# Graph convolution then eight-head graph attention, with layer normalisation and residuals

A Trainium2 kernel in Tile, and a series of changes to it. Each change is traced through the code, then its result is given.

The kernel works through 128 graphs in 32 groups of four; a prologue folds the weights into `wts`, `wqk` and `fpb_bc` and starts the first groups, then a loop runs 44 slots per group. In each slot PE issues one `aggregate` of the current unit or one `multiply` of the unit before it (none before the very first unit), and `PLAN` adds work for the groups from one behind to four ahead. DVE adds masks, takes maxima and turns 32×32 blocks, ACT applies the layer normalisation, `Exp` and `Sigmoid`, Pool does scalings and residual adds, and DMAs move data in, out and between partition blocks of the attention tiles. SBUF is shared by long-lived pools and the `setup` pool on one side, with `turning` and later `attnT` on the right; PSUM has six slots of tag `m` and two accumulators. `tc.manual_schedule` names all five engines, so each queue follows the code's order, and dependencies between queues and releases of slots are tracked by Tile.

## The reference

~~~python
import numpy as np
import jax
import jax.numpy as jnp
def _softmax(x, axis=-1):
    return jax.nn.softmax(x, axis=axis)
def _gelu(x):
    return jax.nn.gelu(x, approximate=True)
def _silu(x):
    return jax.nn.silu(x)
def _sigmoid(x):
    return jax.nn.sigmoid(x)
def _layernorm(x, axis=-1, eps=1e-5):
    m = jnp.mean(x, axis=axis, keepdims=True)
    v = jnp.var(x, axis=axis, keepdims=True)
    return (x - m) / jnp.sqrt(v + eps)
def _scatter_add(tgt, idx, src, axis=0):
    return tgt.at[idx].add(src)
def _segment_sum(src, seg, n):
    return jax.ops.segment_sum(src, seg, n)
kernel_name = 'mk_adj_preln_d2_adj_256_6af9d3'
def setup_inputs(seed: int = 0):
    np.random.seed(seed)
    _w = jnp.asarray
    def _rec_inputs():
        import jax
        import jax.numpy as jnp
        _gk = jax.random.key(seed)
        x = -0.0002928 + 1 * jax.random.normal(jax.random.fold_in(_gk, 1), (128, 128, 256), jnp.float32)
        _a = jax.random.bernoulli(jax.random.fold_in(_gk, 2), 0.03125, (128, 128, 128))
        _a = jnp.logical_or(_a, jnp.swapaxes(_a, -1, -2))
        _a = jnp.logical_or(_a, jnp.eye(128, dtype=bool))
        _af = _a.astype(jnp.float32)
        _af = _af * jax.random.uniform(jax.random.fold_in(_gk, 3), (128, 128, 128), jnp.float32, 0.05, 1)
        adj = _af
        return x, adj
    x, adj = _rec_inputs()
    def _L0_gnn_setup():
        import jax, jax.numpy as jnp
        import numpy as np
        key = jax.random.key(seed)
        k1, k2, k3, k4 = jax.random.split(key, 4)
        B, N, F_in, F_out = (8, 2048, 256, 256)
        x = jax.random.normal(k1, (B, N, F_in), dtype=jnp.float32)
        adj = jax.random.uniform(k2, (B, N, N), dtype=jnp.float32)
        stdv = 1.0 / np.sqrt(F_out)
        weight = jax.random.uniform(k3, (F_in, F_out), dtype=jnp.float32, minval=-stdv, maxval=stdv)
        bias = jax.random.uniform(k4, (F_out,), dtype=jnp.float32, minval=-stdv, maxval=stdv)
        return {'x': x, 'adj': adj, 'weight': weight, 'bias': bias}
    _L0_gnn_all = _L0_gnn_setup()
    _L0_gnn_in = {k: v for k, v in _L0_gnn_all.items() if k in ('weight', 'bias', )}
    del _L0_gnn_all
    def _L1_gnn_setup():
        import jax, jax.numpy as jnp
        import numpy as np
        DIM = 256
        HEADS = 8
        BS = 8
        N = 1024
        NEG = -1000000000.0
        key = jax.random.key(seed)
        ks = jax.random.split(key, 8)
        feats = jax.random.normal(ks[0], (BS, N, DIM), dtype=jnp.float32)
        adj_mat = (jax.random.uniform(ks[1], (BS, N, N)) < 0.1).astype(jnp.float32)
        s = 1.0 / np.sqrt(DIM)
        fc_w = jax.random.normal(ks[2], (DIM, DIM * HEADS), dtype=jnp.float32) * s
        fc_b = jnp.zeros((DIM * HEADS,), dtype=jnp.float32)
        q_w = jax.random.normal(ks[3], (DIM, 1), dtype=jnp.float32) * s
        q_b = jnp.zeros((1,), dtype=jnp.float32)
        k_w = jax.random.normal(ks[4], (DIM, 1), dtype=jnp.float32) * s
        k_b = jnp.zeros((1,), dtype=jnp.float32)
        fp_w = jax.random.normal(ks[5], (DIM * HEADS, DIM), dtype=jnp.float32) * (1.0 / np.sqrt(DIM * HEADS))
        fp_b = jnp.zeros((DIM,), dtype=jnp.float32)
        return {'feats': feats, 'adj_mat': adj_mat, 'fc_w': fc_w, 'fc_b': fc_b, 'q_w': q_w, 'q_b': q_b, 'k_w': k_w, 'k_b': k_b, 'fp_w': fp_w, 'fp_b': fp_b}
    _L1_gnn_all = _L1_gnn_setup()
    _L1_gnn_in = {k: v for k, v in _L1_gnn_all.items() if k in ('fc_w', 'fc_b', 'q_w', 'q_b', 'k_w', 'k_b', 'fp_w', 'fp_b', )}
    del _L1_gnn_all
    return {
        "x": x,
        "adj": adj,
        "L0_gnn_weight": _L0_gnn_in["weight"],
        "L0_gnn_bias": _L0_gnn_in["bias"],
        "L1_gnn_fc_w": _L1_gnn_in["fc_w"],
        "L1_gnn_fc_b": _L1_gnn_in["fc_b"],
        "L1_gnn_q_w": _L1_gnn_in["q_w"],
        "L1_gnn_q_b": _L1_gnn_in["q_b"],
        "L1_gnn_k_w": _L1_gnn_in["k_w"],
        "L1_gnn_k_b": _L1_gnn_in["k_b"],
        "L1_gnn_fp_w": _L1_gnn_in["fp_w"],
        "L1_gnn_fp_b": _L1_gnn_in["fp_b"],
    }
def reference(x, adj, L0_gnn_weight, L0_gnn_bias, L1_gnn_fc_w, L1_gnn_fc_b, L1_gnn_q_w, L1_gnn_q_b, L1_gnn_k_w, L1_gnn_k_b, L1_gnn_fp_w, L1_gnn_fp_b):
    import jax
    import jax.numpy as jnp
    def _L0_gnn_ref(x, adj, weight, bias):
        import jax, jax.numpy as jnp
        import numpy as np
        support = jnp.einsum('bni,io->bno', x, weight)
        out = jnp.einsum('bnm,bmo->bno', adj, support)
        return out + bias
    def _L1_gnn_ref(feats, adj_mat, fc_w, fc_b, q_w, q_b, k_w, k_b, fp_w, fp_b):
        import jax, jax.numpy as jnp
        import numpy as np
        DIM = 256
        HEADS = 8
        BS = 8
        N = 1024
        NEG = -1000000000.0
        bs, n, dim = feats.shape
        feat_proj = (feats @ fc_w + fc_b).reshape(bs, n, HEADS, dim).transpose(0, 2, 1, 3)
        q = feat_proj @ q_w + q_b
        k = feat_proj @ k_w + k_b
        logits = q + jnp.swapaxes(k, -1, -2)
        masked = logits + (1.0 - adj_mat[:, None]) * NEG
        masked = jax.nn.leaky_relu(masked, negative_slope=0.01)
        attn = jax.nn.softmax(masked, axis=-1)
        out = attn @ feat_proj
        out = out.transpose(0, 2, 1, 3).reshape(bs, n, HEADS * dim)
        out = out @ fp_w + fp_b + feats
        return jax.nn.sigmoid(out)
    h = jnp.maximum(_layernorm(x, axis=-1), 0.0)
    x = x + _L0_gnn_ref(h, adj, L0_gnn_weight, L0_gnn_bias)
    h = jnp.maximum(_layernorm(x, axis=-1), 0.0)
    x = x + _L1_gnn_ref(h, adj, L1_gnn_fc_w, L1_gnn_fc_b, L1_gnn_q_w, L1_gnn_q_b, L1_gnn_k_w, L1_gnn_k_b, L1_gnn_fp_w, L1_gnn_fp_b)
    return x
_drawn_inputs = setup_inputs
def setup_inputs(seed=0):
    import zlib
    import numpy as np
    out = dict(_drawn_inputs(seed))
    spreads = {'L1_gnn_fc_b': (0.0, 0.661), 'L1_gnn_fp_b': (0.0, 0.646)}
    factors = {'L0_gnn_bias': 2.747}
    for name, (base, spread) in spreads.items():
        noise = np.random.default_rng([zlib.crc32(name.encode()), seed]).standard_normal(out[name].shape)
        drawn = base * np.exp(spread * noise) if base else spread * noise
        out[name] = jnp.asarray(drawn.astype(out[name].dtype))
    for name, factor in factors.items():
        out[name] = (out[name] * factor).astype(out[name].dtype)
    return out
~~~

## The kernel

This version passes the check below.

~~~python
from contextlib import ExitStack
import concourse.bass as bass
import concourse.tile as tile
from concourse import mybir
from concourse.bass import ts
from concourse.masks import make_identity
from concourse._compat import with_exitstack
FP = mybir.dt.float32
AF = mybir.ActivationFunctionType
ALU = mybir.AluOpType
AX = mybir.AxisListType
PSUM = bass.MemoryType.PSUM
P = 128
D = 256
NC = D // P
H = 8
HD = H * D
GB = 4
Q = 32
NB = P // Q
NEG = -1000000000.0
EPS = 1e-5
@with_exitstack
def gnn_then_gat_kernel(
    ctx: ExitStack,
    tc: tile.TileContext,
    x: bass.AP,
    adj: bass.AP,
    w0: bass.AP,
    b0: bass.AP,
    fc_w: bass.AP,
    fc_b: bass.AP,
    q_w: bass.AP,
    q_b: bass.AP,
    k_w: bass.AP,
    k_b: bass.AP,
    fp_w: bass.AP,
    fp_b: bass.AP,
    out: bass.AP,
):
    nc = tc.nc
    NG = x.shape[0] // GB
    const = ctx.enter_context(tc.tile_pool(name="const", bufs=1))
    io = ctx.enter_context(tc.tile_pool(name="io", bufs=2))
    ident = const.tile([P, P], FP, name="ident")
    make_identity(nc, ident)
    eps = const.tile([P, 1], FP, name="eps")
    nc.vector.memset(eps, EPS)
    gp = ctx.enter_context(tc.tile_pool(name="group", bufs=2))
    at = ctx.enter_context(tc.tile_pool(name="attention", bufs=2))
    small = ctx.enter_context(tc.tile_pool(name="small", bufs=3))
    ps_m = ctx.enter_context(tc.tile_pool(name="ps_m", bufs=6, space=PSUM))
    ps_o = ctx.enter_context(tc.tile_pool(name="ps_o", bufs=1, space=PSUM))
    def load(g):
        xg = io.tile([P, GB, D], FP, name="xg", tag="xg")
        nc.sync.dma_start(xg, x[ts(g, GB)].rearrange("b n d -> n b d"))
        ag = io.tile([P, GB, P], FP, name="ag", tag="ag")
        nc.sync.dma_start(ag, adj[ts(g, GB)].rearrange("b n m -> n b m"))
        return xg, ag
    first = load(0)
    w0_sb = const.tile([P, NC, D], FP, name="w0_sb")
    nc.sync.dma_start(w0_sb, w0.rearrange("(c p) o -> p c o", p=P))
    b0_bc = const.tile([P, D], FP, name="b0_bc")
    nc.sync.dma_start(b0_bc, b0.partition_broadcast(P))
    fpb_bc = const.tile([P, D], FP, name="fpb_bc")
    wts = const.tile([P, 7, H, P], FP, name="wts")
    wt = [wts[:, m] for m in range(7)]
    wqk = const.tile([P, NC, Q], FP, name="wqk")
    nc.gpsimd.memset(wqk, 0.0)
    mq = const.tile([P, 1], FP, name="mq")
    mk = const.tile([P, 1], FP, name="mk")
    lb = const.tile([P, 1], FP, name="lb")
    rb = const.tile([P, 1], FP, name="rb")
    heads = const.tile([P, H], FP, name="heads")
    setup = ExitStack()
    sp = setup.enter_context(tc.tile_pool(name="setup", bufs=1))
    turning = ExitStack()
    tp_ = turning.enter_context(tc.tile_pool(name="turning", bufs=1, side="right"))
    NK = HD // P
    ROWS = NK + 2 * NC
    rows_in = sp.tile([ROWS, P], FP, name="rows_in")
    nc.sync.dma_start(rows_in[0:NK], fc_b.rearrange("(k p) -> k p", p=P))
    nc.sync.dma_start(rows_in[NK : NK + NC], q_w.rearrange("(c p) o -> c (p o)", p=P))
    nc.sync.dma_start(rows_in[NK + NC : ROWS], k_w.rearrange("(c p) o -> c (p o)", p=P))
    fcw = tp_.tile([P, NC, HD], FP, name="fcw")
    for c in range(NC):
        nc.sync.dma_start(fcw[:, c], fc_w[ts(c, P)])
    fpw = sp.tile([P, NK, D], FP, name="fpw")
    qkb = sp.tile([P, 2], FP, name="qkb")
    def more_loads():
        nc.sync.dma_start(fpw, fp_w.rearrange("(k p) o -> p k o", p=P))
        nc.sync.dma_start(qkb[:, 0:1], q_b.partition_broadcast(P))
        nc.sync.dma_start(qkb[:, 1:2], k_b.partition_broadcast(P))
        nc.sync.dma_start(fpb_bc, fp_b.partition_broadcast(P))
    fcwT = sp.tile([P, NK, D], FP, name="fcwT")
    cols = sp.tile([P, ROWS], FP, name="cols")
    ones = sp.tile([P, P], FP, name="ones")
    nc.gpsimd.memset(ones, 1.0)
    fcb_qk = sp.tile([P, NC, NB, Q], FP, name="fcb_qk")
    nc.gpsimd.memset(fcb_qk, 0.0)
    def setup_rows():
        cp = ps_m.tile([P, ROWS], FP, name="cp", tag="m")
        nc.tensor.transpose(cp, rows_in, ident[0:ROWS, 0:ROWS])
        nc.vector.tensor_copy(cols, cp)
        for two in range(2):
            for c in range(NC):
                nc.gpsimd.tensor_tensor(
                    fcb_qk[:, c, :, two * H : two * H + H],
                    cols[:, 0:NK].rearrange("p (h c) -> p c h", c=NC)[:, c]
                    .unsqueeze(1)
                    .to_broadcast([P, NB, H]),
                    cols[:, NK + two * NC + c : NK + two * NC + c + 1]
                    .unsqueeze(2)
                    .to_broadcast([P, NB, H]),
                    ALU.mult,
                )
        rows = sp.tile([P, Q], FP, name="rows")
        nc.vector.tensor_reduce(
            rows, ident.rearrange("p (g r) -> p r g", r=Q), AX.X, ALU.add
        )
        nc.vector.tensor_reduce(mq, rows[:, 0:H], AX.X, ALU.add)
        nc.vector.tensor_reduce(mk, rows[:, H : 2 * H], AX.X, ALU.add)
        nc.vector.tensor_tensor(heads, rows[:, 0:H], rows[:, H : 2 * H], ALU.add)
    def setup_turn(c):
        for k4 in range(NK // 4):
            tp = ps_m.tile([P, 4, P], FP, name="tp", tag="m")
            for kk in range(4):
                nc.tensor.transpose(tp[:, kk, :], fcw[:, c, ts(4 * k4 + kk, P)], ident)
            copy = nc.vector.tensor_copy if k4 % 2 else nc.scalar.copy
            copy(fcwT[:, ts(k4, 4), ts(c, P)], tp)
    def setup_wqk(c):
        qk_cols = cols[:, NK:ROWS].rearrange("p (two c) -> p c two", two=2)
        wp = ps_m.tile([P, H, 2], FP, name="wp", tag="m")
        for h in range(H):
            for kk in range(NC):
                nc.tensor.matmul(
                    wp[:, h, :],
                    lhsT=fcwT[:, NC * h + kk, ts(c, P)],
                    rhs=qk_cols[:, kk, :],
                    start=(kk == 0),
                    stop=(kk == NC - 1),
                )
        nc.vector.tensor_copy(
            wqk[:, c, 0 : 2 * H].rearrange("p (two h) -> p two h", two=2),
            wp.rearrange("p h two -> p two h"),
        )
    def setup_weights(h, c, on_dve):
        to = (slice(0, 5, 4), slice(1, 3))
        mp = ps_m.tile([P, D], FP, name="mp", tag="m")
        for kk in range(NC):
            nc.tensor.matmul(
                mp,
                lhsT=fcwT[:, NC * h + kk, ts(c, P)],
                rhs=fpw[:, NC * h + kk, :],
                start=(kk == 0),
                stop=(kk == NC - 1),
            )
        copy = nc.vector.tensor_copy if on_dve else nc.scalar.copy
        copy(wts[:, to[c], h, :], mp.rearrange("p (o c) -> p o c", c=P))
    def setup_bias():
        bp = ps_m.tile([P, 1], FP, name="bp", tag="m")
        for kk in range(NC):
            nc.tensor.matmul(
                bp,
                lhsT=fcb_qk[:, kk].rearrange("p g r -> p (g r)"),
                rhs=ones[:, 0:1],
                start=(kk == 0),
                stop=(kk == NC - 1),
            )
        bias = sp.tile([P, 1], FP, name="bias")
        both = sp.tile([P, 1], FP, name="both")
        nc.vector.scalar_tensor_tensor(both, mq, qkb[:, 0:1], bp, ALU.mult, ALU.add)
        nc.vector.scalar_tensor_tensor(bias, mk, qkb[:, 1:2], both, ALU.mult, ALU.add)
        nc.vector.scalar_tensor_tensor(lb, bias, mq, mk, ALU.mult, ALU.add)
        nc.vector.scalar_tensor_tensor(rb, bias, mk, mq, ALU.mult, ALU.add)
    NV = NK - 4
    fb = sp.tile([P, D], FP, name="fb")
    fb2 = sp.tile([P, NK - NV, D], FP, name="fb2")
    def setup_fb(k):
        col = cols[:, k : k + 1]
        if k == 0:
            nc.vector.tensor_scalar(fb, fpw[:, k], col, None, ALU.mult)
        else:
            nc.vector.scalar_tensor_tensor(fb, fpw[:, k], col, fb, ALU.mult, ALU.add)
    def setup_fb2():
        n = NK - NV
        nc.gpsimd.tensor_tensor(
            fb2, fpw[:, NV:NK], cols[:, NV:NK].unsqueeze(2).to_broadcast([P, n, D]), ALU.mult
        )
        while n > 1:
            n //= 2
            nc.gpsimd.tensor_tensor(fb2[:, 0:n], fb2[:, 0:n], fb2[:, n : 2 * n], ALU.add)
    def setup_fpb():
        bp = ps_m.tile([P, D], FP, name="fb_ps", tag="m")
        nc.tensor.matmul(bp, lhsT=ones, rhs=fb, start=True, stop=False)
        nc.tensor.matmul(bp, lhsT=ones, rhs=fb2[:, 0], start=False, stop=True)
        nc.vector.tensor_tensor(fpb_bc, bp, fpb_bc, ALU.add)
    def setup_sums(half):
        hs = ts(half, H // 2)
        nc.gpsimd.tensor_tensor(wt[6][:, hs], wt[2][:, hs], wt[4][:, hs], ALU.subtract)
        nc.vector.tensor_tensor(wt[4][:, hs], wt[4][:, hs], wt[0][:, hs], ALU.subtract)
        nc.vector.tensor_tensor(wt[5][:, hs], wt[2][:, hs], wt[4][:, hs], ALU.subtract)
        nc.gpsimd.tensor_tensor(wt[3][:, hs], wt[1][:, hs], wt[5][:, hs], ALU.subtract)
    def stats(s, key, src, b0):
        if b0 == 0:
            s[key] = small.tile([P, GB, 2], FP, name="mv", tag="mv")
        st = small.tile([P, 2, 6], FP, name="st", tag="st")
        for b in range(2):
            nc.vector.bn_stats(st[:, b, :], src[:, b0 + b, :])
            nc.vector.bn_aggr(s[key][:, b0 + b, :], st[:, b, :])
    def scale(s, key):
        rstd = small.tile([P, GB], FP, name="rstd", tag="rstd")
        nc.scalar.activation(rstd, s[key][:, :, 1], AF.Sqrt, bias=eps)
        nc.vector.reciprocal(rstd, rstd)
        nb = small.tile([P, GB], FP, name="nb", tag="nb")
        nc.vector.scalar_tensor_tensor(nb, s[key][:, :, 0], -1.0, rstd, ALU.mult, ALU.mult)
        s[key, "by"] = (rstd, nb)
    def apply(s, key, src, dst, b0):
        rstd, nb = s[key, "by"]
        for b in range(b0, b0 + 2):
            nc.scalar.activation(
                dst[:, b, :], src[:, b, :], AF.Relu,
                bias=nb[:, b : b + 1], scale=rstd[:, b : b + 1],
            )
    def begin(s):
        s["xg"], s["ag"] = load(s["g"]) if s["g"] else first
    def n1_stats(s, half):
        stats(s, "n1", s["xg"], 2 * half)
    def n1_scale(s):
        scale(s, "n1")
    def n1_apply(s, half):
        if half == 0:
            s["h"] = gp.tile([P, GB, D], FP, name="h", tag="h", bufs=1)
        apply(s, "n1", s["xg"], s["h"], 2 * half)
    def add_b0(s):
        nc.gpsimd.tensor_tensor(
            s["xg"], s["xg"], b0_bc.unsqueeze(1).to_broadcast([P, GB, D]), ALU.add
        )
    def make_mask(s):
        s["mask"] = gp.tile([P, GB, P], FP, name="mask", tag="mask")
        nc.gpsimd.tensor_scalar(s["mask"], s["ag"], -1.0, -NEG, ALU.add, ALU.mult)
    def turn_adj(s):
        tp = ps_m.tile([P, GB, P], FP, name="adj_ps", tag="m")
        for b in range(GB):
            nc.tensor.transpose(tp[:, b, :], s["ag"][:, b, :], ident)
        s["adjT"] = gp.tile([P, GB, P], FP, name="adjT", tag="adjT", bufs=1)
        nc.scalar.copy(s["adjT"], tp)
    def first_a(s, b2):
        if b2 == 0:
            s["ahT"] = gp.tile([P, GB, NC, P], FP, name="ahT", tag="ahT", bufs=1)
        pp = ps_m.tile([P, 2, NC, P], FP, name="ah_ps", tag="m")
        for bb in range(2):
            b = 2 * b2 + bb
            for c in range(NC):
                nc.tensor.matmul(
                    pp[:, bb, c, :],
                    lhsT=s["h"][:, b, ts(c, P)],
                    rhs=s["adjT"][:, b, :],
                    start=True,
                    stop=True,
                )
        nc.scalar.copy(s["ahT"][:, ts(b2, 2)], pp)
    def first_b(s, b2):
        if b2 == 0:
            s["x1"] = gp.tile([P, GB, D], FP, name="x1", tag="x1", bufs=4)
        op = ps_m.tile([P, 2, D], FP, name="x1_ps", tag="m")
        for bb in range(2):
            for c in range(NC):
                nc.tensor.matmul(
                    op[:, bb, :],
                    lhsT=s["ahT"][:, 2 * b2 + bb, c, :],
                    rhs=w0_sb[:, c, :],
                    start=(c == 0),
                    stop=(c == NC - 1),
                )
        nc.vector.tensor_tensor(
            s["x1"][:, ts(b2, 2), :], op, s["xg"][:, ts(b2, 2), :], ALU.add
        )
    def n2_stats(s, half):
        stats(s, "n2", s["x1"], 2 * half)
    def n2_scale(s):
        scale(s, "n2")
    def n2_apply(s, half):
        if half == 0:
            s["h2"] = gp.tile([P, GB, D], FP, name="h2", tag="h2", bufs=3)
        apply(s, "n2", s["x1"], s["h2"], 2 * half)
    def turn_h2(s, b2):
        if b2 == 0:
            s["h2T"] = gp.tile([P, GB, NC, P], FP, name="h2T", tag="h2T", bufs=1)
        tp = ps_m.tile([P, 2, NC, P], FP, name="h2T_ps", tag="m")
        for bb in range(2):
            for c in range(NC):
                nc.tensor.transpose(
                    tp[:, bb, c, :], s["h2"][:, 2 * b2 + bb, ts(c, P)], ident
                )
        nc.scalar.copy(s["h2T"][:, ts(b2, 2)], tp)
    def make_qk(s):
        qk = ps_m.tile([P, P], FP, name="qk_ps", tag="m")
        for b in range(GB):
            for c in range(NC):
                nc.tensor.matmul(
                    qk[ts(b, Q), :],
                    lhsT=wqk[:, c, :],
                    rhs=s["h2T"][:, b, c, :],
                    start=(c == 0),
                    stop=(c == NC - 1),
                )
        s["left"] = gp.tile([P, P], FP, name="left", tag="left")
        nc.vector.tensor_scalar(s["left"], qk, mq, lb, ALU.mult, ALU.add)
        kr = small.tile([P, P], FP, name="kr", tag="kr")
        nc.vector.tensor_scalar(kr, qk, mk, rb, ALU.mult, ALU.add)
        s["right"] = gp.tile([P, NB, H, Q], FP, name="right", tag="right", bufs=1)
        nc.gpsimd.tensor_tensor(
            s["right"],
            heads.unsqueeze(1).unsqueeze(3).to_broadcast([P, NB, H, Q]),
            kr.rearrange("p (j c) -> p j c", c=Q).unsqueeze(2).to_broadcast([P, NB, H, Q]),
            ALU.mult,
        )
    def logits(s, half, bs=range(GB)):
        js = ts(half, NB // 2)
        for b in bs:
            lp = ps_m.tile([P, NB // 2, H, Q], FP, name="logits", tag="m")
            s["l", half, b] = lp
            nc.tensor.matmul(
                lp,
                lhsT=s["left"][ts(b, Q), :],
                rhs=s["right"][ts(b, Q), js],
                start=True,
                stop=True,
            )
    def masked(s, half, bs=range(GB)):
        js = ts(half, NB // 2)
        for b in bs:
            if half == 0 and b % 2 == 0:
                s["a", b // 2] = at.tile([P, NB, 2, H, Q], FP, name="attn", tag="attn", bufs=3)
            nc.vector.tensor_tensor(
                s["a", b // 2][:, js, b % 2],
                s["l", half, b],
                s["mask"][:, b, :]
                .rearrange("p (j c) -> p j c", c=Q)[:, js]
                .unsqueeze(2)
                .to_broadcast([P, NB // 2, H, Q]),
                ALU.add,
            )
    def head_max(s, b):
        a = s["a", b // 2][:, :, b % 2]
        nc.vector.scalar_tensor_tensor(a, a, 0.01, a, ALU.mult, ALU.max)
        nmax = s["nmax", b] = small.tile([P, H], FP, name="nmax", tag="nmax", bufs=4)
        nc.vector.tensor_reduce(
            nmax, a.rearrange("p j h c -> p h j c"), AX.XY, ALU.max, negate=True
        )
        s["total", b] = small.tile([P, H], FP, name="total", tag="total", bufs=4)
    def exps(s, b, h0, nh):
        a = s["a", b // 2][:, :, b % 2]
        for h in range(h0, h0 + nh):
            nc.scalar.activation(
                a[:, :, h, :], a[:, :, h, :], AF.Exp,
                bias=s["nmax", b][:, h : h + 1], accum_out=s["total", b][:, h : h + 1],
            )
    def normal(s, b):
        a = s["a", b // 2][:, :, b % 2]
        total = s["total", b]
        nc.vector.reciprocal(total, total)
        nc.gpsimd.tensor_tensor(
            a, a, total.unsqueeze(1).unsqueeze(3).to_broadcast([P, NB, H, Q]), ALU.mult
        )
    def move(s, pair, queues=(nc.sync,)):
        ab = at.tile([P, NB, 2, H, Q], FP, name="attnB", tag="attnB")
        for i in range(NB):
            for j in range(NB):
                queues[(i + j) % len(queues)].dma_start(
                    ab[ts(j, Q), i], s["a", pair][ts(i, Q), j]
                )
        s["ab", pair] = ab
    def turn(s, b):
        aT = s["aT", b] = pool["attnT"].tile([P, H, P], FP, name="attnT", tag="attnT")
        nc.vector.transpose(
            aT.rearrange("p h (i r) -> p i h r", r=Q), s["ab", b // 2][:, :, b % 2]
        )
    HU = H // 2
    def aggregate(u, b, c):
        s, pair, half = u["s"], u["pair"], u["half"]
        u["g", b, c] = ps_m.tile([P, HU, P], FP, name="g_ps", tag="m")
        nc.tensor.matmul(
            u["g", b, c],
            lhsT=s["h2"][:, 2 * pair + b, ts(c, P)],
            rhs=s["aT", 2 * pair + b][:, ts(half, HU), :],
            start=True,
            stop=True,
        )
    def take(u, b, c):
        g, f = u["g", b, c], u["f"]
        def new(m):
            f[m] = pool["un"].tile([P, HU, P], FP, name=f"f{m}", tag=f"f{m}")
            return f[m]
        if (b, c) == (0, 0):
            nc.scalar.copy(new(0), g)
        elif (b, c) == (1, 1):
            nc.scalar.copy(new(3), g)
        elif (b, c) == (1, 0):
            nc.vector.tensor_tensor(new(4), g, f[3], ALU.add)
            nc.vector.tensor_tensor(new(6), f[0], g, ALU.subtract)
            nc.gpsimd.tensor_tensor(new(5), f[4], f[0], ALU.subtract)
        else:
            nc.scalar.copy(new(1), g)
            nc.gpsimd.tensor_tensor(new(2), f[1], f[5], ALU.subtract)
    SLOT = [(0, 0), (0, 3), (1, 2), (0, 1), (0, 2), (1, 0), (1, 1)]
    ORDER = [("g", 0, 0), 3, 0, ("g", 1, 1), 1, 4, ("g", 1, 0), 6, 5, ("g", 0, 1), 2]
    FIRST = (3, 6)
    LAST = (4, 2)
    def multiply(u, m):
        half = u["half"]
        bank, slot = SLOT[m]
        if half == 0 and m in FIRST:
            u["s"]["acc", u["pair"], bank] = ps_o.tile(
                [P, 4, P], FP, name=f"acc{bank}", tag=f"acc{bank}"
            )
        acc = u["s"]["acc", u["pair"], bank]
        for h in range(HU):
            nc.tensor.matmul(
                acc[:, slot, :],
                lhsT=u["f"][m][:, h, :],
                rhs=wt[m][:, half * HU + h, :],
                start=(half == 0 and h == 0 and m in FIRST),
                stop=(half == 1 and h == HU - 1 and m in LAST),
            )
    def combine(u, m):
        s, pair = u["s"], u["pair"]
        z = s["z"][:, ts(pair, 2), :].rearrange("p b (h o) -> p (b h) o", o=P)
        def add(o, a, b):
            nc.vector.tensor_tensor(o, a, b, ALU.add)
        def both(t):
            return t.unsqueeze(1).to_broadcast([P, 2, P])
        acc = s["acc", pair, m == 2]
        if m == 4:
            p1 = small.tile([P, P], FP, name="p1", tag="p1", bufs=2)
            w = s["w"] = small.tile([P, 2, P], FP, name="w", tag="w", bufs=2)
            nc.vector.tensor_copy(p1, acc[:, 0])
            add(w, acc[:, 1:3], both(p1))
            add(z[:, 0], acc[:, 3], p1)
        elif m == 2:
            w = s["w"]
            p6 = small.tile([P, P], FP, name="p6", tag="p6", bufs=2)
            v = small.tile([P, 2, P], FP, name="v", tag="v", bufs=2)
            nc.vector.tensor_copy(p6, acc[:, 0])
            add(v, acc[:, 1:3], both(p6))
            add(z[:, 2:4], w, both(v[:, 0]))
            add(z[:, 1], w[:, 1], v[:, 1])
    def residual_a(s, pair):
        js = ts(pair, 2)
        nc.gpsimd.tensor_tensor(
            s["h2"][:, js], s["h2"][:, js], fpb_bc.unsqueeze(1).to_broadcast([P, 2, D]), ALU.add
        )
    def residual_b(s, pair):
        js = ts(pair, 2)
        nc.gpsimd.tensor_tensor(s["z"][:, js], s["z"][:, js], s["h2"][:, js], ALU.add)
    def sigmoid(s, b0, nb):
        z = s["z"][:, b0 : b0 + nb]
        nc.scalar.activation(z, z, AF.Sigmoid)
    def finish(s, b0, nb):
        bs = slice(b0, b0 + nb)
        nc.gpsimd.tensor_tensor(s["z"][:, bs], s["z"][:, bs], s["x1"][:, bs], ALU.add)
        nc.sync.dma_start(
            out[GB * s["g"] + b0 : GB * s["g"] + b0 + nb].rearrange("b n d -> n b d"),
            s["z"][:, bs],
        )
    PLAN = [
        (0, "u", take, 0, 0, 0),
        (0, 1, logits, 0),
        (0, 1, masked, 0),
        (1, 2, add_b0),
        (3, "u", take, 0, 1, 1),
        (3, 1, logits, 1),
        (3, 1, masked, 1),
        (4, 2, make_mask),
        (6, 1, head_max, 0),
        (8, 2, turn_adj),
        (8, "u", take, 0, 1, 0),
        (9, "u", take, 0, 0, 1),
        (9, "u", combine, -1, 4),
        (9, 1, exps, 0, 0, 4),
        (10, 1, head_max, 1),
        (11, "u", take, 1, 0, 0),
        (11, "u", combine, -1, 2),
        (11, -1, residual_b, 1),
        (11, 1, exps, 0, 4, 4),
        (12, 1, normal, 0),
        (13, 2, first_a, 0),
        (13, 2, first_a, 1),
        (13, 1, exps, 1, 0, 1),
        (13, 1, head_max, 2),
        (14, "u", take, 1, 1, 1),
        (14, 1, exps, 1, 1, 3),
        (15, 1, exps, 1, 4, 4),
        (16, 0, turn, 3),
        (16, 2, first_b, 0),
        (17, 1, normal, 1),
        (17, "u", take, 1, 1, 0),
        (17, 1, exps, 2, 0, 4),
        (18, 2, first_b, 1),
        (18, 1, exps, 2, 4, 2),
        (18, 1, head_max, 3),
        (19, 2, n2_stats, 0),
        (20, "u", take, 1, 0, 1),
        (20, 1, exps, 2, 6, 2),
        (20, 1, move, 0),
        (21, 0, residual_a, 0),
        (21, 2, n2_stats, 1),
        (21, 1, exps, 3, 0, 2),
        (22, 1, normal, 2),
        (22, "u", take, 2, 0, 0),
        (23, 1, exps, 3, 2, 3),
        (24, 1, exps, 3, 5, 3),
        (25, "u", take, 2, 1, 1),
        (25, -1, sigmoid, 0, GB),
        (26, 2, n2_scale),
        (26, 3, n1_scale),
        (26, 1, normal, 3),
        (27, "u", combine, 1, 4),
        (27, 2, n2_apply, 0),
        (28, 2, n2_apply, 1),
        (28, "u", take, 2, 1, 0),
        (29, 3, n1_apply, 0),
        (29, 1, turn, 0),
        (30, 4, begin),
        (30, 1, move, 1),
        (31, "u", take, 2, 0, 1),
        (31, 1, turn, 1),
        (32, "u", combine, 1, 2),
        (32, 0, residual_b, 0),
        (33, 2, turn_h2, 0),
        (33, "u", take, 3, 0, 0),
        (33, 2, turn_h2, 1),
        (34, 3, n1_apply, 1),
        (34, -1, finish, 0, GB),
        (36, "u", take, 3, 1, 1),
        (37, 2, make_qk),
        (39, "u", take, 3, 1, 0),
        (39, 4, n1_stats, 0),
        (41, 4, n1_stats, 1),
        (42, "u", take, 3, 0, 1),
        (43, 1, turn, 2),
        (43, 0, residual_a, 1),
    ]
    groups = [{"g": g} for g in range(NG)]
    pool = {}
    ctx.enter_context(
        tc.manual_schedule(
            engines={
                mybir.EngineType.PE,
                mybir.EngineType.Activation,
                mybir.EngineType.DVE,
                mybir.EngineType.Pool,
                mybir.EngineType.SP,
            }
        )
    )
    s0, s1, s2, s3 = groups[:4]
    begin(s0)
    begin(s1)
    more_loads()
    for half in range(2):
        n1_stats(s0, half)
    n1_scale(s0)
    turn_adj(s0)
    for half in range(2):
        n1_apply(s0, half)
    setup_rows()
    first_a(s0, 0)
    first_a(s0, 1)
    add_b0(s0)
    make_mask(s0)
    first_b(s0, 0)
    first_b(s0, 1)
    setup_turn(0)
    for half in range(2):
        n2_stats(s0, half)
    n2_scale(s0)
    setup_turn(1)
    turning.close()
    pool["attnT"] = ctx.enter_context(tc.tile_pool(name="attnT", bufs=4, side="right"))
    n2_apply(s0, 0)
    n2_apply(s0, 1)
    for half in range(2):
        n1_stats(s1, half)
    n1_scale(s1)
    setup_bias()
    begin(s2)
    setup_fb2()
    for k in range(NV):
        setup_fb(k)
    setup_wqk(0)
    turn_h2(s0, 0)
    turn_h2(s0, 1)
    setup_wqk(1)
    make_qk(s0)
    for half in range(2):
        n1_apply(s1, half)
    turn_adj(s1)
    make_mask(s1)
    add_b0(s1)
    for half in range(2):
        n1_stats(s2, half)
    logits(s0, 0, (0, 1))
    logits(s0, 1, (0, 1))
    masked(s0, 0, (0, 1))
    masked(s0, 1, (0, 1))
    first_a(s1, 0)
    first_a(s1, 1)
    head_max(s0, 0)
    exps(s0, 0, 0, H)
    head_max(s0, 1)
    first_b(s1, 0)
    first_b(s1, 1)
    exps(s0, 1, 0, H)
    setup_weights(0, 0, True)
    normal(s0, 0)
    n2_stats(s1, 0)
    setup_weights(0, 1, True)
    n2_stats(s1, 1)
    setup_weights(1, 0, True)
    normal(s0, 1)
    setup_weights(1, 1, True)
    n2_scale(s1)
    n1_scale(s2)
    for half in range(2):
        n2_apply(s1, half)
    for h in range(2, 4):
        setup_weights(h, 0, True)
        setup_weights(h, 1, True)
    turn_h2(s1, 0)
    turn_h2(s1, 1)
    move(s0, 0, (nc.sync, nc.sync, nc.scalar))
    setup_weights(4, 0, True)
    setup_weights(4, 1, True)
    make_qk(s1)
    logits(s0, 0, (2, 3))
    masked(s0, 0, (2, 3))
    logits(s0, 1, (2, 3))
    masked(s0, 1, (2, 3))
    for h in range(5, H):
        setup_weights(h, 0, False)
        setup_weights(h, 1, False)
    head_max(s0, 2)
    setup_sums(0)
    setup_fpb()
    exps(s0, 2, 0, H)
    turn(s0, 0)
    turn(s0, 1)
    setup.close()
    pool["un"] = ctx.enter_context(tc.tile_pool(name="unit", bufs=2))
    FIRST_PLAN = [
        (1, normal, s0, 2),
        (1, head_max, s0, 3),
        (1, n1_apply, s2, 0),
        (1, n1_apply, s2, 1),
        (3, exps, s0, 3, 0, H),
        (5, begin, s3),
        (6, normal, s0, 3),
        (6, move, s0, 1),
        (7, setup_sums, 1),
        (18, turn, s0, 2),
        (18, turn, s0, 3),
        (21, n1_stats, s3, 0),
        (22, n1_stats, s3, 1),
    ]
    units = [None]
    for g in range(NG):
        cur = groups[g]
        cur["z"] = gp.tile([P, GB, D], FP, name="z", tag="z")
        last = units[-1]
        units = [{"s": cur, "pair": i // 2, "half": i % 2, "f": {}} for i in range(4)]
        for slot in range(4 * len(ORDER)):
            n, i = divmod(slot, len(ORDER))
            o = ORDER[i]
            if isinstance(o, tuple):
                aggregate(units[n], o[1], o[2])
            elif n or last:
                multiply(units[n - 1] if n else last, o)
            if g == 0:
                for at_, f, *args in FIRST_PLAN:
                    if at_ == slot:
                        f(*args)
            for at_, who, f, *args in PLAN:
                if at_ != slot or (g == 0 and f is turn and who == 0):
                    continue
                if who == "u":
                    u = last if args[0] < 0 else units[args[0]]
                    if u:
                        f(u, *args[1:])
                elif g + who in range(NG):
                    f(groups[g + who], *args)
            if g == NG - 1 and slot == 33:
                sigmoid(cur, 0, 2)
            if g == NG - 1 and slot == 35:
                finish(cur, 0, 2)
    for o in ORDER:
        if not isinstance(o, tuple):
            multiply(units[3], o)
            combine(units[3], o)
    residual_b(cur, 1)
    sigmoid(cur, 2, 2)
    finish(cur, 2, 2)
_INS = [
    "x", "adj", "L0_gnn_weight", "L0_gnn_bias", "L1_gnn_fc_w", "L1_gnn_fc_b", "L1_gnn_q_w",
    "L1_gnn_q_b", "L1_gnn_k_w", "L1_gnn_k_b", "L1_gnn_fp_w", "L1_gnn_fp_b",
]
_OUTS = [((128, 128, 256), "float32")]
def kernel(**inputs):
    import numpy as _np
    import concourse.bacc as _bacc
    import concourse.tile as _tile
    from concourse import mybir as _mybir
    from concourse.bass_utils import run_bass_kernel_spmd as _run
    nc = _bacc.Bacc("TRN2", target_bir_lowering=False, num_devices=1)
    arrays, args = {}, []
    for name in _INS:
        a = _np.ascontiguousarray(inputs[name])
        arrays[f"in_{name}_dram"] = a
        args.append(nc.dram_tensor(f"in_{name}_dram", a.shape, _mybir.dt.from_np(a.dtype), kind="ExternalInput").ap())
    for i, (shape, dtype) in enumerate(_OUTS):
        dt = _mybir.dt.from_np(_np.dtype(dtype))
        args.append(nc.dram_tensor(f"out_{i}_dram", shape, dt, kind="ExternalOutput").ap())
    with _tile.TileContext(nc) as tc:
        gnn_then_gat_kernel(tc, *args)
    r = _run(nc, [arrays], core_ids=[0])
    got = tuple(r.results[0][f"out_{i}_dram"] for i in range(len(_OUTS)))
    return got[0]
~~~

## The check

Each version is built for the chip and then run in the instruction-level simulator with its race detector on. The run must end, and the outputs must be finite and agree with the reference within bounds. A version can fail by a data race (a PSUM bank conflict among them), a semaphore race, a deadlock, NaN or inf, wrong values, a read of memory that it has not written, or a refusal by the build. The simulator fills memory that was never written with NaN and refuses most reads of bytes that still belong to an earlier tile. Tile gives a tile its slot at its first write; tiles of one tag take their slots in the order in which the code first writes them, while other ready work may be reordered; a deadlock over slots is found when the kernel is built.

## Change 1, to the kernel above

~~~diff
--- before.py
+++ after.py
@@ -173,7 +173,7 @@
         nc.vector.scalar_tensor_tensor(bias, mk, qkb[:, 1:2], both, ALU.mult, ALU.add)
         nc.vector.scalar_tensor_tensor(lb, bias, mq, mk, ALU.mult, ALU.add)
         nc.vector.scalar_tensor_tensor(rb, bias, mk, mq, ALU.mult, ALU.add)
-    NV = NK - 4
+    NV = NK // 2
     fb = sp.tile([P, D], FP, name="fb")
     fb2 = sp.tile([P, NK - NV, D], FP, name="fb2")
     def setup_fb(k):
@@ -332,7 +332,7 @@
         js = ts(half, NB // 2)
         for b in bs:
             if half == 0 and b % 2 == 0:
-                s["a", b // 2] = at.tile([P, NB, 2, H, Q], FP, name="attn", tag="attn", bufs=3)
+                s["a", b // 2] = at.tile([P, NB, 2, H, Q], FP, name="attn", tag="attn")
             nc.vector.tensor_tensor(
                 s["a", b // 2][:, js, b % 2],
                 s["l", half, b],
@@ -373,7 +373,7 @@
                 )
         s["ab", pair] = ab
     def turn(s, b):
-        aT = s["aT", b] = pool["attnT"].tile([P, H, P], FP, name="attnT", tag="attnT")
+        aT = s["aT", b] = at.tile([P, H, P], FP, name="attnT", tag="attnT", bufs=4)
         nc.vector.transpose(
             aT.rearrange("p h (i r) -> p i h r", r=Q), s["ab", b // 2][:, :, b % 2]
         )
@@ -599,8 +599,6 @@
     turn_adj(s1)
     make_mask(s1)
     add_b0(s1)
-    for half in range(2):
-        n1_stats(s2, half)
     logits(s0, 0, (0, 1))
     logits(s0, 1, (0, 1))
     masked(s0, 0, (0, 1))
@@ -614,56 +612,53 @@
     first_b(s1, 1)
     exps(s0, 1, 0, H)
     setup_weights(0, 0, True)
+    setup_weights(0, 1, True)
     normal(s0, 0)
-    n2_stats(s1, 0)
-    setup_weights(0, 1, True)
-    n2_stats(s1, 1)
-    setup_weights(1, 0, True)
+    for half in range(2):
+        n2_stats(s1, half)
+    for half in range(2):
+        n1_stats(s2, half)
     normal(s0, 1)
-    setup_weights(1, 1, True)
     n2_scale(s1)
     n1_scale(s2)
     for half in range(2):
         n2_apply(s1, half)
-    for h in range(2, 4):
+    for h in range(1, 3):
         setup_weights(h, 0, True)
         setup_weights(h, 1, True)
+    move(s0, 0, 3 * [nc.sync] + 2 * [nc.scalar])
+    setup_weights(3, 0, True)
+    setup_weights(3, 1, True)
     turn_h2(s1, 0)
     turn_h2(s1, 1)
-    move(s0, 0, (nc.sync, nc.sync, nc.scalar))
-    setup_weights(4, 0, True)
-    setup_weights(4, 1, True)
     make_qk(s1)
     logits(s0, 0, (2, 3))
     masked(s0, 0, (2, 3))
     logits(s0, 1, (2, 3))
     masked(s0, 1, (2, 3))
-    for h in range(5, H):
-        setup_weights(h, 0, False)
+    for h in range(4, H):
+        setup_weights(h, 0, h == 4)
         setup_weights(h, 1, False)
-    head_max(s0, 2)
-    setup_sums(0)
-    setup_fpb()
-    exps(s0, 2, 0, H)
     turn(s0, 0)
     turn(s0, 1)
+    setup_fpb()
+    head_max(s0, 2)
+    exps(s0, 2, 0, H)
+    setup_sums(0)
+    setup_sums(1)
     setup.close()
     pool["un"] = ctx.enter_context(tc.tile_pool(name="unit", bufs=2))
-    FIRST_PLAN = [
-        (1, normal, s0, 2),
-        (1, head_max, s0, 3),
-        (1, n1_apply, s2, 0),
-        (1, n1_apply, s2, 1),
-        (3, exps, s0, 3, 0, H),
-        (5, begin, s3),
-        (6, normal, s0, 3),
-        (6, move, s0, 1),
-        (7, setup_sums, 1),
-        (18, turn, s0, 2),
-        (18, turn, s0, 3),
-        (21, n1_stats, s3, 0),
-        (22, n1_stats, s3, 1),
-    ]
+    head_max(s0, 3)
+    normal(s0, 2)
+    for half in range(2):
+        n1_apply(s2, half)
+    exps(s0, 3, 0, H)
+    begin(s3)
+    normal(s0, 3)
+    move(s0, 1)
+    turn(s0, 2)
+    n1_stats(s3, 0)
+    n1_stats(s3, 1)
     units = [None]
     for g in range(NG):
         cur = groups[g]
@@ -677,12 +672,8 @@
                 aggregate(units[n], o[1], o[2])
             elif n or last:
                 multiply(units[n - 1] if n else last, o)
-            if g == 0:
-                for at_, f, *args in FIRST_PLAN:
-                    if at_ == slot:
-                        f(*args)
             for at_, who, f, *args in PLAN:
-                if at_ != slot or (g == 0 and f is turn and who == 0):
+                if at_ != slot:
                     continue
                 if who == "u":
                     u = last if args[0] < 0 else units[args[0]]
~~~

The change enlarges `fb2` to eight chunks, gives `attn` two buffers, allocates `attnT` from the `attention` pool, reorders the prologue and moves the `FIRST_PLAN` work, except `turn(s0, 3)`, ahead of the loop. Two things are to be checked: whether `attention` with four `attnT` buffers fits in SBUF beside `setup` and `turning`, and whether `move(s0, 1)` can release its `attn` slot before `masked(s1, 0)` needs it.

`attention` opens before `setup` and stays open to the end. Per partition its tags now cost 2 × 8 KiB for `attn`, 2 × 8 for `attnB` and 4 × 4 for `attnT`: 48 KiB. `const` takes about 32.9 KiB, `io` 12, `group` 59 and `small` about 8.2. In `setup`, `fpw` and `fcwT` take 16 each and the eight-chunk `fb2` takes 8, so that pool reaches about 43.3. The sum is about 203.5 KiB.

`turning` holds `fcw`, NC × HD × 4 bytes = 16 KiB, and closes only after `setup_turn(1)`, so it lives beside all of these. The total is 219.5 KiB. The Trainium skill's page "SBUF — State Buffer" gives ≈208 KiB usable per partition.

At the other place, `head_max(s0, 3)`, `normal(s0, 3)` and `move(s0, 1)` all stand before the loop, and `masked(s1, 0)` is slot 0 inside it, so that slot is released in time. The memory comes first: the build cannot place `turning`.

Verdict: the build refuses it.

Result: the version was refused by the build.

~~~text
ValueError: Not enough space for pool "turning" with 16 kb per partition, max_allocated=0 in MemoryType.SB. There was 4.375 kb per partition left
  Pool allocated at kernel.py:78
  line 716, in kernel: gnn_then_gat_kernel(tc, *args)
~~~

## Change 2, to the kernel above

~~~diff
--- before.py
+++ after.py
@@ -173,7 +173,7 @@
         nc.vector.scalar_tensor_tensor(bias, mk, qkb[:, 1:2], both, ALU.mult, ALU.add)
         nc.vector.scalar_tensor_tensor(lb, bias, mq, mk, ALU.mult, ALU.add)
         nc.vector.scalar_tensor_tensor(rb, bias, mk, mq, ALU.mult, ALU.add)
-    NV = NK - 4
+    NV = NK // 2
     fb = sp.tile([P, D], FP, name="fb")
     fb2 = sp.tile([P, NK - NV, D], FP, name="fb2")
     def setup_fb(k):
@@ -492,7 +492,7 @@
         (14, "u", take, 1, 1, 1),
         (14, 1, exps, 1, 1, 3),
         (15, 1, exps, 1, 4, 4),
-        (16, 0, turn, 3),
+        (19, 0, turn, 3),
         (16, 2, first_b, 0),
         (17, 1, normal, 1),
         (17, "u", take, 1, 1, 0),
@@ -641,28 +641,28 @@
     for h in range(5, H):
         setup_weights(h, 0, False)
         setup_weights(h, 1, False)
-    head_max(s0, 2)
     setup_sums(0)
     setup_fpb()
-    exps(s0, 2, 0, H)
     turn(s0, 0)
     turn(s0, 1)
     setup.close()
     pool["un"] = ctx.enter_context(tc.tile_pool(name="unit", bufs=2))
     FIRST_PLAN = [
-        (1, normal, s0, 2),
-        (1, head_max, s0, 3),
+        (1, head_max, s0, 2),
         (1, n1_apply, s2, 0),
         (1, n1_apply, s2, 1),
-        (3, exps, s0, 3, 0, H),
+        (3, exps, s0, 2, 0, 4),
+        (4, exps, s0, 2, 4, 4),
+        (4, head_max, s0, 3),
+        (5, normal, s0, 2),
         (5, begin, s3),
-        (6, normal, s0, 3),
-        (6, move, s0, 1),
+        (6, exps, s0, 3, 0, H),
         (7, setup_sums, 1),
-        (18, turn, s0, 2),
-        (18, turn, s0, 3),
-        (21, n1_stats, s3, 0),
-        (22, n1_stats, s3, 1),
+        (9, normal, s0, 3),
+        (9, move, s0, 1),
+        (16, n1_stats, s3, 0),
+        (18, n1_stats, s3, 1),
+        (19, turn, s0, 2),
     ]
     units = [None]
     for g in range(NG):
@@ -677,12 +677,11 @@
                 aggregate(units[n], o[1], o[2])
             elif n or last:
                 multiply(units[n - 1] if n else last, o)
-            if g == 0:
-                for at_, f, *args in FIRST_PLAN:
-                    if at_ == slot:
-                        f(*args)
+            for at_, f, *args in FIRST_PLAN:
+                if g == 0 and at_ == slot:
+                    f(*args)
             for at_, who, f, *args in PLAN:
-                if at_ != slot or (g == 0 and f is turn and who == 0):
+                if at_ != slot:
                     continue
                 if who == "u":
                     u = last if args[0] < 0 else units[args[0]]
~~~

The change splits the bias fold evenly between `fb` and `fb2`, delays the first group's later softmax and turns within `FIRST_PLAN`, and leaves `turn(s0, 3)` to `PLAN`. Two things are to be checked: whether `turn(s0, 3)` runs once, before the `aggregate` that reads it, and whether the larger `fb2` fits in SBUF beside three `attn` buffers and the `turning` pool.

`FIRST_PLAN` now holds `(19, turn, s0, 2)` and no `turn` of tile 3. The test `g == 0 and f is turn and who == 0` is gone, so `(19, 0, turn, 3)` in `PLAN` serves `s0` at g = 0, a single time. `move(s0, 1)` is issued at slot 9. Unit 2 covers slots 22 to 32: `("g", 0, 0)` reads tile 2 at slot 22 and `("g", 1, 1)` reads tile 3 at slot 25. The turn is issued once and ahead of its reader.

`attn` keeps `bufs=3`, which is 24 KiB per partition, and `attnB` adds 16, so `attention` takes 40 KiB. `const` takes about 32.9, `io` 12, `group` 59 and `small` about 8.2. `NV = NK // 2` makes `fb2` eight chunks of 1 KiB, which brings `setup` to about 43.3.

Those six pools hold about 195.5 KiB. `turning` is open beside them and needs 16 KiB for `fcw`. The sum of 211.5 KiB exceeds the ≈208 KiB usable, so the build cannot place `turning`.

Verdict: the build refuses it.

Result: the version was refused by the build.

~~~text
ValueError: Not enough space for pool "turning" with 16 kb per partition, max_allocated=0 in MemoryType.SB. There was 12.375 kb per partition left
  Pool allocated at kernel.py:78
  line 724, in kernel: gnn_then_gat_kernel(tc, *args)
~~~

## Change 3, to the kernel above

~~~diff
--- before.py
+++ after.py
@@ -173,7 +173,7 @@
         nc.vector.scalar_tensor_tensor(bias, mk, qkb[:, 1:2], both, ALU.mult, ALU.add)
         nc.vector.scalar_tensor_tensor(lb, bias, mq, mk, ALU.mult, ALU.add)
         nc.vector.scalar_tensor_tensor(rb, bias, mk, mq, ALU.mult, ALU.add)
-    NV = NK - 4
+    NV = NK // 2
     fb = sp.tile([P, D], FP, name="fb")
     fb2 = sp.tile([P, NK - NV, D], FP, name="fb2")
     def setup_fb(k):
@@ -332,7 +332,7 @@
         js = ts(half, NB // 2)
         for b in bs:
             if half == 0 and b % 2 == 0:
-                s["a", b // 2] = at.tile([P, NB, 2, H, Q], FP, name="attn", tag="attn", bufs=3)
+                s["a", b // 2] = at.tile([P, NB, 2, H, Q], FP, name="attn", tag="attn")
             nc.vector.tensor_tensor(
                 s["a", b // 2][:, js, b % 2],
                 s["l", half, b],
@@ -599,8 +599,6 @@
     turn_adj(s1)
     make_mask(s1)
     add_b0(s1)
-    for half in range(2):
-        n1_stats(s2, half)
     logits(s0, 0, (0, 1))
     logits(s0, 1, (0, 1))
     masked(s0, 0, (0, 1))
@@ -614,13 +612,13 @@
     first_b(s1, 1)
     exps(s0, 1, 0, H)
     setup_weights(0, 0, True)
+    setup_weights(0, 1, True)
     normal(s0, 0)
-    n2_stats(s1, 0)
-    setup_weights(0, 1, True)
-    n2_stats(s1, 1)
-    setup_weights(1, 0, True)
+    for half in range(2):
+        n2_stats(s1, half)
+    for half in range(2):
+        n1_stats(s2, half)
     normal(s0, 1)
-    setup_weights(1, 1, True)
     n2_scale(s1)
     n1_scale(s2)
     for half in range(2):
@@ -638,32 +636,29 @@
     masked(s0, 0, (2, 3))
     logits(s0, 1, (2, 3))
     masked(s0, 1, (2, 3))
-    for h in range(5, H):
-        setup_weights(h, 0, False)
+    for h in range(4, H):
+        setup_weights(h, 0, h == 4)
         setup_weights(h, 1, False)
-    head_max(s0, 2)
-    setup_sums(0)
-    setup_fpb()
-    exps(s0, 2, 0, H)
     turn(s0, 0)
     turn(s0, 1)
+    setup_fpb()
+    head_max(s0, 2)
+    exps(s0, 2, 0, H)
+    setup_sums(0)
+    setup_sums(1)
     setup.close()
     pool["un"] = ctx.enter_context(tc.tile_pool(name="unit", bufs=2))
-    FIRST_PLAN = [
-        (1, normal, s0, 2),
-        (1, head_max, s0, 3),
-        (1, n1_apply, s2, 0),
-        (1, n1_apply, s2, 1),
-        (3, exps, s0, 3, 0, H),
-        (5, begin, s3),
-        (6, normal, s0, 3),
-        (6, move, s0, 1),
-        (7, setup_sums, 1),
-        (18, turn, s0, 2),
-        (18, turn, s0, 3),
-        (21, n1_stats, s3, 0),
-        (22, n1_stats, s3, 1),
-    ]
+    head_max(s0, 3)
+    normal(s0, 2)
+    for half in range(2):
+        n1_apply(s2, half)
+    exps(s0, 3, 0, H)
+    begin(s3)
+    normal(s0, 3)
+    move(s0, 1)
+    turn(s0, 2)
+    n1_stats(s3, 0)
+    n1_stats(s3, 1)
     units = [None]
     for g in range(NG):
         cur = groups[g]
@@ -677,12 +672,8 @@
                 aggregate(units[n], o[1], o[2])
             elif n or last:
                 multiply(units[n - 1] if n else last, o)
-            if g == 0:
-                for at_, f, *args in FIRST_PLAN:
-                    if at_ == slot:
-                        f(*args)
             for at_, who, f, *args in PLAN:
-                if at_ != slot or (g == 0 and f is turn and who == 0):
+                if at_ != slot:
                     continue
                 if who == "u":
                     u = last if args[0] < 0 else units[args[0]]
~~~

The change enlarges `fb2`, gives `attn` two buffers, reorders the prologue's `setup_weights` and statistics calls, and replaces `FIRST_PLAN` with straight code before the loop. Two things are to be checked: whether `move(s0, 1)` can free its `attn` slot before `masked(s1, 0)` takes it, and whether the `setup_weights` calls write every head of `wts` before `setup_sums` and `multiply` read it.

`attn` now takes the pool's `bufs=2`. `masked(s0, 0, (0, 1))` fills one slot and `masked(s0, 0, (2, 3))` the other. `move(s0, 0, …)` reads the first in the prologue. `head_max(s0, 3)`, `exps(s0, 3, 0, H)`, `normal(s0, 3)` and `move(s0, 1)` stand before the loop, and so does `turn(s0, 2)` on DVE, which waits for the `attnB` tile that this move fills. `masked(s1, 0)` follows on DVE at slot 0, so both slots are released for it.

The `setup_weights` calls cover head 0, `range(2, 4)` for heads 2 and 3, then head 4, then `range(4, H)` for heads 4 to 7. Head 4 is filled twice and head 1 never. Only these calls fill indices 0, 1, 2 and 4 of `wts` initially, and no memset touches the tile.

`setup_sums(0)` covers heads 0 to 3. Its first instruction subtracts `wt[4][:, hs]` from `wt[2][:, hs]`, and head 1 of both is unwritten.

Verdict: it reads memory that it has not written, or goes out of bounds.

Result: the version read memory that it had not written, or went out of bounds.

~~~text
RuntimeError: Attempt to read data for sbuf tensor wts_92 (id: 13) accessed memory that's partially uninitialized
~~~

## Change 4, to the kernel above

~~~diff
--- before.py
+++ after.py
@@ -173,7 +173,7 @@
         nc.vector.scalar_tensor_tensor(bias, mk, qkb[:, 1:2], both, ALU.mult, ALU.add)
         nc.vector.scalar_tensor_tensor(lb, bias, mq, mk, ALU.mult, ALU.add)
         nc.vector.scalar_tensor_tensor(rb, bias, mk, mq, ALU.mult, ALU.add)
-    NV = NK - 4
+    NV = NK // 2
     fb = sp.tile([P, D], FP, name="fb")
     fb2 = sp.tile([P, NK - NV, D], FP, name="fb2")
     def setup_fb(k):
@@ -332,7 +332,7 @@
         js = ts(half, NB // 2)
         for b in bs:
             if half == 0 and b % 2 == 0:
-                s["a", b // 2] = at.tile([P, NB, 2, H, Q], FP, name="attn", tag="attn", bufs=3)
+                s["a", b // 2] = at.tile([P, NB, 2, H, Q], FP, name="attn", tag="attn")
             nc.vector.tensor_tensor(
                 s["a", b // 2][:, js, b % 2],
                 s["l", half, b],
@@ -599,8 +599,6 @@
     turn_adj(s1)
     make_mask(s1)
     add_b0(s1)
-    for half in range(2):
-        n1_stats(s2, half)
     logits(s0, 0, (0, 1))
     logits(s0, 1, (0, 1))
     masked(s0, 0, (0, 1))
@@ -614,56 +612,53 @@
     first_b(s1, 1)
     exps(s0, 1, 0, H)
     setup_weights(0, 0, True)
+    setup_weights(0, 1, True)
     normal(s0, 0)
-    n2_stats(s1, 0)
-    setup_weights(0, 1, True)
-    n2_stats(s1, 1)
-    setup_weights(1, 0, True)
+    for half in range(2):
+        n2_stats(s1, half)
+    for half in range(2):
+        n1_stats(s2, half)
     normal(s0, 1)
-    setup_weights(1, 1, True)
     n2_scale(s1)
     n1_scale(s2)
     for half in range(2):
         n2_apply(s1, half)
-    for h in range(2, 4):
+    for h in range(1, 3):
         setup_weights(h, 0, True)
         setup_weights(h, 1, True)
+    move(s0, 0, 3 * [nc.sync] + 2 * [nc.scalar])
+    setup_weights(3, 0, True)
+    setup_weights(3, 1, True)
     turn_h2(s1, 0)
     turn_h2(s1, 1)
-    move(s0, 0, (nc.sync, nc.sync, nc.scalar))
-    setup_weights(4, 0, True)
-    setup_weights(4, 1, True)
     make_qk(s1)
     logits(s0, 0, (2, 3))
     masked(s0, 0, (2, 3))
     logits(s0, 1, (2, 3))
     masked(s0, 1, (2, 3))
-    for h in range(5, H):
-        setup_weights(h, 0, False)
+    for h in range(4, H):
+        setup_weights(h, 0, h == 4)
         setup_weights(h, 1, False)
-    head_max(s0, 2)
-    setup_sums(0)
-    setup_fpb()
-    exps(s0, 2, 0, H)
     turn(s0, 0)
     turn(s0, 1)
+    setup_fpb()
+    head_max(s0, 2)
+    exps(s0, 2, 0, H)
+    setup_sums(0)
+    setup_sums(1)
     setup.close()
     pool["un"] = ctx.enter_context(tc.tile_pool(name="unit", bufs=2))
-    FIRST_PLAN = [
-        (1, normal, s0, 2),
-        (1, head_max, s0, 3),
-        (1, n1_apply, s2, 0),
-        (1, n1_apply, s2, 1),
-        (3, exps, s0, 3, 0, H),
-        (5, begin, s3),
-        (6, normal, s0, 3),
-        (6, move, s0, 1),
-        (7, setup_sums, 1),
-        (18, turn, s0, 2),
-        (18, turn, s0, 3),
-        (21, n1_stats, s3, 0),
-        (22, n1_stats, s3, 1),
-    ]
+    head_max(s0, 3)
+    normal(s0, 2)
+    for half in range(2):
+        n1_apply(s2, half)
+    exps(s0, 3, 0, H)
+    begin(s3)
+    normal(s0, 3)
+    move(s0, 1)
+    turn(s0, 2)
+    n1_stats(s3, 0)
+    n1_stats(s3, 1)
     units = [None]
     for g in range(NG):
         cur = groups[g]
@@ -677,12 +672,8 @@
                 aggregate(units[n], o[1], o[2])
             elif n or last:
                 multiply(units[n - 1] if n else last, o)
-            if g == 0:
-                for at_, f, *args in FIRST_PLAN:
-                    if at_ == slot:
-                        f(*args)
             for at_, who, f, *args in PLAN:
-                if at_ != slot or (g == 0 and f is turn and who == 0):
+                if at_ != slot:
                     continue
                 if who == "u":
                     u = last if args[0] < 0 else units[args[0]]
~~~

The change enlarges `fb2`, gives `attn` two buffers, issues `move(s0, 0)` earlier over a five-entry queue list, regroups `setup_weights`, and runs the `FIRST_PLAN` work, except `turn(s0, 3)`, before the loop. Two things are to be checked: whether the regrouped `setup_weights` calls fill every head of `wts` before `setup_sums`, and whether both `attn` slots of `s0` can be released before `masked(s1, 0)` writes its tiles.

`setup_weights` fills head `h` of `wts` at indices 0 and 4 for `c` = 0, and at 1 and 2 for `c` = 1. The calls cover head 0, `range(1, 3)`, head 3 and `range(4, H)`: sixteen calls, each pair once. `setup_sums(0)` and `setup_sums(1)` come after all of them and derive indices 3, 5 and 6 for heads 0–3 and 4–7. The first `multiply` is at slot 12, so it finds every head filled.

`attn` has two slots, one per pair of `s0`. `move(s0, 0, …)` is issued in the prologue after `normal(s0, 1)`. `head_max(s0, 3)`, `exps(s0, 3, 0, H)`, `normal(s0, 3)` and `move(s0, 1)` precede the loop, and `attnB` has a slot for each move. Nothing they need is queued behind `masked(s1, 0)` at slot 0, so both slots come free. In later groups, moves at slots 20 and 30 precede the next slot 0.

The eight-chunk `fb2` brings `setup` to about 43.3 KiB; with `attention` at 32, `turning` at 16, and `const`, `io`, `group` and `small` at about 112.2 together, the total is about 203.5 of ≈208 KiB.

Verdict: it passes the check.

Result: the version passed the check.

## Change 5, to the kernel above

~~~diff
--- before.py
+++ after.py
@@ -173,7 +173,7 @@
         nc.vector.scalar_tensor_tensor(bias, mk, qkb[:, 1:2], both, ALU.mult, ALU.add)
         nc.vector.scalar_tensor_tensor(lb, bias, mq, mk, ALU.mult, ALU.add)
         nc.vector.scalar_tensor_tensor(rb, bias, mk, mq, ALU.mult, ALU.add)
-    NV = NK - 4
+    NV = NK // 2
     fb = sp.tile([P, D], FP, name="fb")
     fb2 = sp.tile([P, NK - NV, D], FP, name="fb2")
     def setup_fb(k):
~~~

The change splits the bias fold evenly, so `setup_fb` accumulates eight chunks in `fb` and `setup_fb2` multiplies and sums the other eight in `fb2`. Two things are to be checked: whether the halving loop reduces all eight chunks into `fb2[:, 0]` without overlap, and whether the `setup` pool with the larger `fb2` fits in SBUF beside `turning` and the long-lived pools.

`NV` becomes 8, so `setup_fb` covers chunks 0 to 7 and `setup_fb2` covers 8 to 15. The halving loop starts at n = 8: it adds chunks 4–7 to 0–3, then 2–3 to 0–1, then 1 to 0. Each trip's output is its first input, and the second input lies outside it. After three trips `fb2[:, 0]` holds the sum of eight products, so the arithmetic is right.

`fb2` is now [P, 8, D] in fp32, 8 KiB per partition, 4 KiB more. With `fpw` and `fcwT` at 16 each and about 3.3 of smaller tiles, `setup` takes about 43.3 KiB. Beside it stand `const` at about 32.9, `io` at 12, `group` at 59, `small` at about 8.2, and `attention` at 40, from three `attn` and two `attnB` buffers of 8. Together they hold about 195.5 KiB.

`turning` is opened after `setup` and closed after `setup_turn(1)`; `fcw` needs 16 KiB there. The Trainium skill's page "SBUF — State Buffer" gives ≈208 KiB usable, and 211.5 are asked for, so `turning` cannot be placed.

Verdict: the build refuses it.

Result: the version was refused by the build.

~~~text
ValueError: Not enough space for pool "turning" with 16 kb per partition, max_allocated=0 in MemoryType.SB. There was 12.375 kb per partition left
  Pool allocated at kernel.py:78
  line 725, in kernel: gnn_then_gat_kernel(tc, *args)
~~~
